# A change to a kernel

A Trainium2 kernel in Tile for eight cores. Each change is traced through the code before it is run; then its result is given, and at the end why.

## The reference

~~~python
import numpy as np
import jax
import jax.numpy as jnp
def _softmax(x, axis=-1):
    return jax.nn.softmax(x, axis=axis)
def _gelu(x):
    return jax.nn.gelu(x, approximate=True)
def _silu(x):
    return jax.nn.silu(x)
def _sigmoid(x):
    return jax.nn.sigmoid(x)
def _layernorm(x, axis=-1, eps=1e-05):
    m = jnp.mean(x, axis=axis, keepdims=True)
    v = jnp.var(x, axis=axis, keepdims=True)
    return (x - m) / jnp.sqrt(v + eps)
def _scatter_add(tgt, idx, src, axis=0):
    return tgt.at[idx].add(src)
def _segment_sum(src, seg, n):
    return jax.ops.segment_sum(src, seg, n)
kernel_name = 'mk_xattn_seq_d1_seqx_r4_17b4b7'
def setup_float32(seed: int=0):
    np.random.seed(seed)
    _w = jnp.asarray
    def _rec_inputs():
        import jax
        import jax.numpy as jnp
        _rk = jax.random.key(0)
        x = -0.000719 + 1.001 * jax.random.normal(jax.random.fold_in(_rk, 1), (8, 512, 320), jnp.float32)
        _lenS = 512 - jax.random.randint(jax.random.fold_in(_rk, 7), (8,), 0, max(1, 512 // 4) + 1, jnp.int32)
        _lenS2 = 512 - jax.random.randint(jax.random.fold_in(_rk, 8), (8,), 0, max(1, 512 // 4) + 1, jnp.int32)
        _ctx_2048P = jax.random.normal(jax.random.fold_in(_rk, 11), (8, 16, 512), jnp.float32)
        _ctx_2048c = jax.random.dirichlet(jax.random.fold_in(_rk, 511), 0.3 * jnp.ones((16,), jnp.float32), (8, 512))
        _ctx_2048t = jnp.einsum('bsk,bkd->bsd', _ctx_2048c, _ctx_2048P)
        _ctx_2048t = _ctx_2048t * jax.lax.rsqrt(jnp.mean(jnp.square(_ctx_2048t)) + 1e-12) * 0.953939
        ctx_2048 = 0.00257118 + 0.99863 * (_ctx_2048t + 0.3 * jax.random.normal(jax.random.fold_in(_rk, 611), (8, 512, 512), jnp.float32))
        fside_S_0 = jax.random.uniform(jax.random.fold_in(_rk, 12), (512,), jnp.float32, 0.0, 0.999706)
        return (x, ctx_2048, fside_S_0)
    x, ctx_2048, fside_S_0 = _rec_inputs()
    def _L0_xattn_setup():
        import jax, jax.numpy as jnp
        import numpy as np
        HEADS = 20
        NUM_TOKENS = 4
        IP_SCALE = 1.0
        SEM_SCALE = 0.5
        RESCALE = 1.0
        EPS = 1e-12
        def _l2norm(x, axis=-1):
            n = jnp.sqrt(jnp.sum(x * x, axis=axis, keepdims=True))
            return x / jnp.maximum(n, EPS)
        key = jax.random.key(0)
        ks = jax.random.split(key, 10)
        B, S, C = (2, 256, 320)
        T, E = (81, 512)
        inp = {'hidden_states': jax.random.normal(ks[0], (B, S, C), jnp.float32), 'encoder_hidden_states': jax.random.normal(ks[1], (B, T, E), jnp.float32), 'spatial_mask': jax.random.uniform(ks[2], (S,), jnp.float32), 'W_q': jax.random.normal(ks[3], (C, C), jnp.float32) * C ** (-0.5), 'W_k': jax.random.normal(ks[4], (E, C), jnp.float32) * E ** (-0.5), 'W_v': jax.random.normal(ks[5], (E, C), jnp.float32) * E ** (-0.5), 'W_k_ip': jax.random.normal(ks[6], (E, C), jnp.float32) * E ** (-0.5), 'W_v_ip': jax.random.normal(ks[7], (E, C), jnp.float32) * E ** (-0.5), 'W_out': jax.random.normal(ks[8], (C, C), jnp.float32) * C ** (-0.5), 'b_out': jnp.zeros((C,), jnp.float32)}
        return inp
    _L0_xattn_all = _L0_xattn_setup()
    _L0_xattn_in = {k: v for k, v in _L0_xattn_all.items() if k in ('W_q', 'W_k', 'W_v', 'W_k_ip', 'W_v_ip', 'W_out', 'b_out')}
    del _L0_xattn_all
    return {'x': x, 'ctx_2048': ctx_2048, 'fside_S_0': fside_S_0, 'L0_xattn_W_q': _L0_xattn_in['W_q'], 'L0_xattn_W_k': _L0_xattn_in['W_k'], 'L0_xattn_W_v': _L0_xattn_in['W_v'], 'L0_xattn_W_k_ip': _L0_xattn_in['W_k_ip'], 'L0_xattn_W_v_ip': _L0_xattn_in['W_v_ip'], 'L0_xattn_W_out': _L0_xattn_in['W_out'], 'L0_xattn_b_out': _L0_xattn_in['b_out']}
def reference_float32(x, ctx_2048, fside_S_0, L0_xattn_W_q, L0_xattn_W_k, L0_xattn_W_v, L0_xattn_W_k_ip, L0_xattn_W_v_ip, L0_xattn_W_out, L0_xattn_b_out):
    import jax
    import jax.numpy as jnp
    def _L0_xattn_ref(hidden_states, encoder_hidden_states, spatial_mask, W_q, W_k, W_v, W_k_ip, W_v_ip, W_out, b_out):
        import jax, jax.numpy as jnp
        import numpy as np
        HEADS = 20
        NUM_TOKENS = 4
        IP_SCALE = 1.0
        SEM_SCALE = 0.5
        RESCALE = 1.0
        EPS = 1e-12
        def _l2norm(x, axis=-1):
            n = jnp.sqrt(jnp.sum(x * x, axis=axis, keepdims=True))
            return x / jnp.maximum(n, EPS)
        B, S, C = hidden_states.shape
        H = HEADS
        Dh = C // H
        attn_scale = Dh ** (-0.5)
        residual = hidden_states
        text_ehs = encoder_hidden_states[:, :-NUM_TOKENS]
        ip_ehs = encoder_hidden_states[:, -NUM_TOKENS:]
        def heads(x):
            return x.reshape(B, -1, H, Dh).transpose(0, 2, 1, 3)
        q = heads(hidden_states @ W_q)
        k_t = heads(text_ehs @ W_k)
        v_t = heads(text_ehs @ W_v)
        scores_t = jnp.einsum('bhsd,bhtd->bhst', q, k_t) * attn_scale
        probs_t = jax.nn.softmax(scores_t, axis=-1)
        text_out = jnp.einsum('bhst,bhtd->bhsd', probs_t, v_t)
        text_out = text_out.transpose(0, 2, 1, 3).reshape(B, S, C)
        k_ip = heads(ip_ehs @ W_k_ip)
        v_ip = heads(ip_ehs @ W_v_ip)
        attn_scores = jnp.einsum('bhsd,bhnd->bhsn', q, k_ip) * attn_scale
        qsem = jnp.einsum('bhst,bte->bhse', probs_t, text_ehs)
        qsem = _l2norm(qsem)
        ip_n = _l2norm(ip_ehs)
        sem = jnp.einsum('bhse,bne->bhsn', qsem, ip_n)
        sem = jax.lax.stop_gradient(sem)
        fused = attn_scores + SEM_SCALE * sem
        probs_ip = jax.nn.softmax(fused, axis=-1)
        probs_ip = probs_ip * spatial_mask[None, None, :, None]
        ip_out = jnp.einsum('bhsn,bhnd->bhsd', probs_ip, v_ip)
        ip_out = ip_out.transpose(0, 2, 1, 3).reshape(B, S, C)
        out = text_out + IP_SCALE * ip_out
        out = out @ W_out + b_out
        out = out + residual
        return out / RESCALE
    x = _L0_xattn_ref(x, ctx_2048, fside_S_0, L0_xattn_W_q, L0_xattn_W_k, L0_xattn_W_v, L0_xattn_W_k_ip, L0_xattn_W_v_ip, L0_xattn_W_out, L0_xattn_b_out)
    return x
_drawn_inputs = setup_float32
def setup_float32(seed=0):
    import zlib
    import numpy as np
    out = dict(_drawn_inputs(seed))
    spreads = {'L0_xattn_b_out': (0.0, 0.1)}
    factors = {}
    for name, (base, spread) in spreads.items():
        noise = np.random.default_rng([zlib.crc32(name.encode()), seed]).standard_normal(out[name].shape)
        drawn = base * np.exp(spread * noise) if base else spread * noise
        out[name] = jnp.asarray(drawn.astype(out[name].dtype))
    for name, factor in factors.items():
        out[name] = (out[name] * factor).astype(out[name].dtype)
    return out
def setup_inputs():
    return {k: jnp.asarray(v).astype(jnp.bfloat16) for k, v in setup_float32(0).items()}
def reference(**inputs):
    out = reference_float32(**{k: v.astype(jnp.float32) for k, v in inputs.items()})
    return jax.tree.map(lambda v: v.astype(jnp.bfloat16), out)
~~~

## The kernel

This version passes the check below.

~~~python
import numpy as np
import ml_dtypes
import concourse.bass as bass
from concourse import mybir
from contextlib import ExitStack
F32 = mybir.dt.float32
BF = mybir.dt.bfloat16
I32 = mybir.dt.int32
ACT = mybir.ActivationFunctionType
ALU = mybir.AluOpType
AX = mybir.AxisListType
ENG = mybir.EngineType
HEADS = [0, 2, 4, 6, 1, 3, 5, 7, 8, 10, 12, 14, 9, 11, 13, 15, 16, 18, 17, 19]
BLK = [0, 0, 1, 1, 2]
TK = [128, 128, 128, 124]
NU = 20
GUARD_STEP = 5
BOUND2 = 120.0 ** 2
def input_shard_spec():
    return {
        "x": (("core_a", "core_b", "hbm"), None, None),
        "ctx_2048": (("core_a", "core_b", "hbm"), None, None),
    }
def _const():
    ident = np.eye(128, dtype=np.float32)
    ind = np.zeros((128, 32), np.float32)
    mq = np.zeros((128, 3, 20), np.float32)
    mv = np.zeros((128, 3, 20), np.float32)
    par = np.zeros((128, 5), np.float32)
    one = np.zeros((128, 5), np.float32)
    for p in range(128):
        ind[p, p // 32] = 1.0
        for blk in range(3):
            c = blk * 128 + (p if blk < 2 else p % 64)
            mq[p, blk, c // 16] = 1
            if blk < 2 or p < 64:
                mv[p, blk, c // 16] = 1
        g, odd = p // 32, (p // 16) % 2
        for quad in range(5):
            want = quad % 2 if quad < 4 else (0 if g < 2 else 1)
            par[p, quad] = 1.0 if odd == want else 0.0
            one[p, quad] = 1.0 if (odd != want and p % 16 == 0) else 0.0
    f = np.concatenate([mq.reshape(128, 60), mv.reshape(128, 60), par, one], 1)
    b = np.concatenate([ident, ind], 1)
    return b.astype(ml_dtypes.bfloat16), f.astype(np.float32)
def kernel(tc, ins, outs):
    nc = tc.nc
    with ExitStack() as st:
        _body(tc, nc, ins, outs[0], st)
def _body(tc, nc, ins, out, st):
    x, ctx, fs = ins["x"], ins["ctx_2048"], ins["fside_S_0"]
    Wq, Wk, Wv = ins["L0_xattn_W_q"], ins["L0_xattn_W_k"], ins["L0_xattn_W_v"]
    Wki, Wvi = ins["L0_xattn_W_k_ip"], ins["L0_xattn_W_v_ip"]
    Wo, bo = ins["L0_xattn_W_out"], ins["L0_xattn_b_out"]
    b_np, f_np = _const()
    b_d = nc.inline_tensor(b_np, name="c_ident")
    f_d = nc.inline_tensor(f_np, name="c_masks")
    PS = bass.MemoryType.PSUM
    pe, dve, act, pool = nc.tensor, nc.vector, nc.scalar, nc.gpsimd
    cst = st.enter_context(tc.tile_pool(name="cst", bufs=1))
    wk = st.enter_context(tc.tile_pool(name="wk", bufs=3))
    fw = st.enter_context(tc.tile_pool(name="fw", bufs=2))
    def ct(shape, dt, name):
        return cst.tile(shape, dt, name=name)
    ctx_sb = ct([128, 4, 512], BF, "ctx_sb")
    x_sb = ct([128, 4, 384], BF, "x_sb")
    wq_sb = ct([128, 3, 384], BF, "wq_sb")
    wk_sb = ct([128, 4, 384], BF, "wk_sb")
    wvg_sb = ct([128, 4, 324], BF, "wvg_sb")
    wki_sb = ct([128, 4, 384], BF, "wki_sb")
    wvi_sb = ct([128, 4, 384], BF, "wvi_sb")
    wf_sb = ct([128, 4, 320], BF, "wf_sb")
    fs_sb = ct([128, 4], BF, "fs_sb")
    cb = ct([128, 160], BF, "cb")
    fm = ct([128, 130], F32, "fm")
    ident, ind = cb[:, 0:128], cb[:, 128:160]
    ctxT = ct([128, 4, 512], BF, "ctxT")
    xT = ct([128, 3, 512], BF, "xT")
    qM = ct([128, 4, 5, 128], BF, "qM")
    kM = ct([128, 5, 512], BF, "kM")
    sq = ct([128, 2, 5, 512], BF, "sq")
    R = ct([128, 20, 128], BF, "R")
    W = ct([128, 5, 128], BF, "W")
    M = ct([128, 4, 512], BF, "M")
    VG = ct([128, 4, 20, 32], BF, "VG")
    E21 = ct([128, 32], BF, "E21")
    ones = ct([128, 128], BF, "ones")
    warm = ct([128, 512], BF, "warm")
    kbd = ct([128, 3, 20, 4], BF, "kbd")
    vbd = ct([128, 3, 20, 4], BF, "vbd")
    ipsq = ct([128, 4, 4], BF, "ipsq")
    ipr = ct([128, 4], F32, "ipr")
    fs32 = ct([128, 4], F32, "fs32")
    gm = ct([128, 8], F32, "gm")
    okb = ct([128, 2], BF, "okb")
    cnt = ct([1, 4], F32, "cnt")
    flag = ct([1, 1], I32, "flag")
    Fs = [ct([128, 512], BF, "F%d" % i) for i in range(2)]
    def r4(w):
        return w.rearrange("(k p) c -> p k c", p=128)
    sy, sc_ = nc.sync, nc.scalar
    sc_.dma_start(cb[:], b_d[:, :])
    sy.dma_start(ctx_sb[:, 0, :], ctx[0, 0:128, :])
    sc_.dma_start(ctx_sb[:, 1, :], ctx[0, 128:256, :])
    sy.dma_start(ctx_sb[:, 2, :], ctx[0, 256:384, :])
    sc_.dma_start(ctx_sb[:, 3, :], ctx[0, 384:512, :])
    pool.dma_start(fm[:], f_d[:, :])
    sy.dma_start(wk_sb[:, :, 0:320], r4(Wk[:, :]))
    sc_.dma_start(x_sb[:, :, 0:320], r4(x[0]))
    sy.dma_start(wq_sb[:, 0:2, 0:320], r4(Wq[0:256, :]))
    sc_.dma_start(wq_sb[0:64, 2, 0:320], Wq[256:320, :])
    sy.dma_start(wvg_sb[:, :, 0:320], r4(Wv[:, :]))
    dve.memset(warm[:], 0.0)
    pool.memset(x_sb[:, :, 320:384], 0.0)
    pool.memset(wq_sb[64:128, 2, 0:320], 0.0)
    pool.memset(ones[:], 1.0)
    pool.memset(E21[:], 0.0)
    pool.memset(E21[:, 21:22], 1.0)
    pool.memset(VG[:], 0.0)
    pool.memset(VG[:, :, :, 16:17], 1.0)
    pool.memset(wf_sb[:, 2:4, :], 0.0)
    pool.memset(W[:], 0.0)
    for F in Fs:
        pool.memset(F[:, 320:512], 0.0)
        pool.memset(F[:, 464:465], 1.0)
    sy.dma_start(wki_sb[:, :, 0:320], r4(Wki[:, :]))
    sy.dma_start(wvi_sb[:, :, 0:320], r4(Wvi[:, :]))
    sy.dma_start(wf_sb[:, 0:2, :], r4(Wo[0:256, :]))
    sy.dma_start(wf_sb[0:64, 2, :], Wo[256:320, :])
    sy.dma_start(wf_sb[80:81, 3, :], bo[:].rearrange("(o c) -> o c", o=1))
    sy.dma_start(fs_sb[:], fs[:].rearrange("(k p) -> p k", p=128))
    for w in (wk_sb, wq_sb, wki_sb, wvi_sb):
        pool.tensor_copy(w[:, :, 320:384], w[:, :, 256:320])
    act.preload_act_table_set("natural_log_exp_and_others")
    yp = st.enter_context(tc.tile_pool(name="yp", bufs=3, space=PS))
    op = st.enter_context(tc.tile_pool(name="op", bufs=1, space=PS))
    evs = [0]
    def evac(o, i):
        evs[0] += 1
        (dve.tensor_copy if evs[0] % 2 else act.copy)(o, i)
    def kq(blk, tk, tq):
        def lhs(w, kc):
            return w[:, kc, blk * 128:(blk + 1) * 128]
        quads = [q for q in range(5) if BLK[q] == blk]
        for kc in range(4):
            pe.matmul(tk[:], lhs(wk_sb, kc), ctxT[:, kc, :], start=kc == 0, stop=kc == 3)
        for i, q in enumerate(quads):
            p, o = fm[:, 120 + q:121 + q], fm[:, 125 + q:126 + q]
            if i == 0:
                dve.tensor_scalar(kM[:, q, :], tk[:], p, o, ALU.mult, ALU.add)
            else:
                act.activation(kM[:, q, :], tk[:], ACT.Identity, bias=o, scale=p)
        for kc in range(3):
            pe.matmul(tq[:], lhs(wq_sb, kc), xT[:, kc, :], start=kc == 0, stop=kc == 2)
        for i, q in enumerate(quads):
            p = fm[:, 120 + q:121 + q]
            if i == 0:
                dve.tensor_scalar(qM[:, :, q, :], tq[:].rearrange("p (b s) -> p b s", b=4), p, None, ALU.mult)
            else:
                act.mul(qM[:, :, q, :], tq[:].rearrange("p (b s) -> p b s", b=4), p)
        for q in quads:
            pool.tensor_tensor(sq[:, 0, q, :], kM[:, q, :], kM[:, q, :], ALU.mult)
            act.activation(sq[:, 1, q, :].rearrange("p (b s) -> p b s", b=4), qM[:, :, q, :], ACT.Square)
    def ytile(shape, dt=F32):
        return yp.tile(shape, dt, name="y", tag="y")
    def gram(j):
        n = 128 * (j + 1)
        t = ytile([128, 512])
        for ec in range(4):
            pe.matmul(t[:, :n], ctxT[:, ec, j * 128:(j + 1) * 128], ctxT[:, ec, 0:n], start=ec == 0, stop=ec == 3)
        dve.tensor_copy(M[:, j, n - 128:n], t[:, n - 128:n])
        if j:
            act.mul(M[:, j, 0:n - 128], t[:, 0:n - 128], 2.0)
    def ipnorm():
        pool.tensor_tensor(ipsq[:], ctxT[:, :, 508:512], ctxT[:, :, 508:512], ALU.mult)
        pool.tensor_copy(wvg_sb[:, :, 320:324], ctxT[:, :, 508:512])
        t = ytile([128, 4])
        for ec in range(4):
            pe.matmul(t[:], ones[:], ipsq[:, ec, :], start=ec == 0, stop=ec == 3)
        dve.tensor_scalar(ipr[:], t[:], 1e-24, float(2.0 ** 20), ALU.max, ALU.mult)
        act.activation(ipr[:], ipr[:], ACT.Ln)
        act.activation(ipr[:], ipr[:], ACT.Exp, scale=-0.5)
        dve.tensor_scalar(ipr[:], ipr[:], 1024.0, None, ALU.mult)
    def vg(tb):
        t = ytile([128, 324])
        for ec in range(4):
            pe.matmul(t[:], ctxT[:, ec, tb * 128:(tb + 1) * 128], wvg_sb[:, ec, :], start=ec == 0, stop=ec == 3)
        act.copy(VG[:, tb, 0:16, 0:16].rearrange("p (b a g) d -> p b a g d", b=2, a=2),
                 t[:, 0:256].rearrange("p (b g a d) -> p b a g d", b=2, g=4, a=2))
        act.copy(VG[:, tb, 16:20, 0:16].rearrange("p (a g) d -> p a g d", a=2),
                 t[:, 256:320].rearrange("p (g a d) -> p a g d", g=2, a=2))
        dve.tensor_tensor(VG[:, tb, :, 17:21], t[:, 320:324].unsqueeze(1).broadcast_to([128, 20, 4]),
                          ipr[:].unsqueeze(1).broadcast_to([128, 20, 4]), ALU.mult)
    def ipw():
        dve.tensor_copy(fs32[:], fs_sb[:])
        for (w, bd, off) in ((wki_sb, kbd, 0), (wvi_sb, vbd, 60)):
            t = ytile([128, 3, 4])
            for blk in range(3):
                for ec in range(4):
                    pe.matmul(t[:, blk, :], w[:, ec, blk * 128:blk * 128 + 128], ctxT[:, ec, 508:512], start=ec == 0, stop=ec == 3)
            for blk in range(3):
                dve.tensor_tensor(
                    bd[:, blk, :, :],
                    fm[:, off + blk * 20:off + blk * 20 + 20].unsqueeze(2).broadcast_to([128, 20, 4]),
                    t[:, blk, :].unsqueeze(1).broadcast_to([128, 20, 4]), ALU.mult)
        t = ytile([128, 320])
        for kc in range(3):
            pe.matmul(t[0:80, :], vbd[:, kc, :, :].rearrange("p u n -> p (u n)"), wf_sb[:, kc, :], start=kc == 0, stop=kc == 2)
        act.copy(wf_sb[0:80, 3, :], t[0:80, :])
    P, Z = {}, {}
    def scores_at(kq_, qq_, pt):
        S = sp.tile([128, 4, 512], F32, name="S", tag="S")
        for tb in range(4):
            for g in range(4):
                pe.matmul(S[:, g, tb * 128:(tb + 1) * 128], kq_(32 * g, tb), qq_(32 * g),
                          start=True, stop=True, tile_position=(32 * g, 0))
        for hf in range(2):
            act.activation(pt[:, 2 * hf:2 * hf + 2, :, :].rearrange("p g t s -> p g (t s)"),
                           S[:, 2 * hf:2 * hf + 2, :], ACT.Exp, scale=0.25)
    def scores(u):
        sb, quad = divmod(u, 5)
        if u not in P:
            P[u] = wk.tile([128, 4, 4, 128], BF, name="P", tag="P")
        scores_at(lambda r, tb: kM[r:r + 32, quad, tb * 128:(tb + 1) * 128], lambda r: qM[r:r + 32, sb, quad, :], P[u])
    def Y_at(p, z, i):
        y = ytile([128, 512])
        m = TK[i]
        for j in range(i, 4):
            k = TK[j]
            pe.matmul(y[:m, :].rearrange("p (g s) -> p g s", g=4), M[:k, j, i * 128:i * 128 + m], p[:k, :, j, :],
                      start=j == i, stop=j == 3)
        dve.tensor_tensor(z[:m, i, :].rearrange("p (g s) -> p g s", g=4),
                          y[:m, :].rearrange("p (g s) -> p g s", g=4), p[:m, :, i, :], ALU.mult)
    def Y(u, i):
        if u not in Z:
            Z[u] = wk.tile([128, 4, 512], BF, name="Z", tag="Z")
        Y_at(P[u], Z[u], i)
    def outp_at(p, z, v, r):
        o = op.tile([128, 128], F32, name="O", tag="O")
        for j in range(4):
            k = TK[j]
            for g in range(4):
                pe.matmul(o[32 * g:32 * g + 32, :], v(k, j, g), p[:k, g, j, :],
                          start=j == 0, stop=False, tile_position=(0, 32 * g))
        for j in range(4):
            k = TK[j]
            for g in range(4):
                pe.matmul(o[32 * g:32 * g + 32, :], E21[:k, :], z[:k, j, g * 128:(g + 1) * 128],
                          start=False, stop=j == 3, tile_position=(0, 32 * g))
        act.copy(r, o[:])
    def outp(u):
        sb, quad = divmod(u, 5)
        outp_at(P[u], Z[u], lambda k, j, g: VG[:k, j, quad * 4 + g, :], R[:, u, :])
    fin = {}
    def fin0(sb):
        d = fin[sb] = {}
        t = ytile([128, 20, 32], BF)
        for quad in range(5):
            if quad < 4:
                b, a = divmod(quad, 2)
                dst = t[:, b * 8:b * 8 + 8, :].rearrange("p (g a) r -> p a g r", a=2)[:, a]
            else:
                dst = t[:, 16:20, :].rearrange("p (g a) r -> p a g r", a=2)
            pe.transpose(dst, R[:, sb * 5 + quad, :], ident)
        T = d["T"] = fw.tile([128, 20, 32], BF, name="Tt", tag="Tt")
        act.copy(T[:], t[:])
        i = ytile([128, 80])
        for quad in range(5):
            pe.matmul(i[:], qM[:, sb, quad, :], kbd[:, BLK[quad], :, :].rearrange("p u n -> p (u n)"),
                      start=quad == 0, stop=quad == 4)
        ips = d["ips"] = fw.tile([128, 80], F32, name="ips", tag="ips")
        act.copy(ips[:], i[:])
    def fin1(sb):
        d = fin[sb]
        e = dve if sb == 3 else pool
        T, F = d["T"], Fs[sb % 2]
        sc = d["sc"] = fw.tile([128, 8, 20], F32, name="sc", tag="sc")
        rden, n2, L, r, w = [sc[:, i, :] for i in range(5)]
        dve.reciprocal(rden, T[:, :, 16])
        e.tensor_tensor(n2, T[:, :, 21], rden, ALU.mult)
        e.tensor_tensor(n2, n2, rden, ALU.mult)
        e.tensor_scalar(n2, n2, 1e-24, float(2.0 ** 20), ALU.max, ALU.mult)
        act.activation(L, n2, ACT.Ln)
        act.activation(r, L, ACT.Exp, scale=-0.5)
        e.tensor_tensor(F[:, 0:320].rearrange("p (u d) -> p u d", u=20), T[:, :, 0:16],
                          rden.unsqueeze(2).broadcast_to([128, 20, 16]), ALU.mult)
    def fin2(sb):
        d = fin[sb]
        e = dve if sb == 3 else pool
        T, ips, sc = d["T"], d["ips"], d["sc"]
        big = d["big"] = fw.tile([128, 3, 20, 4], F32, name="big", tag="big")
        rden, n2, L, r, w, mx, sm, rs = [sc[:, i, :] for i in range(8)]
        sem, f1, ee = big[:, 0], big[:, 1], big[:, 2]
        fl = "p u n -> p (u n)"
        e.tensor_scalar(w, r, 2048.0, None, ALU.mult)
        e.tensor_tensor(w, w, rden, ALU.mult)
        e.tensor_tensor(sem, T[:, :, 17:21], w.unsqueeze(2).broadcast_to([128, 20, 4]), ALU.mult)
        e.tensor_scalar(sem, sem, 2.0, -2.0, ALU.min, ALU.max)
        e.tensor_tensor(f1.rearrange(fl), sem.rearrange(fl), ips[:], ALU.add)
        dve.tensor_reduce(mx, f1, AX.X, ALU.max)
        e.tensor_tensor(f1, f1, mx.unsqueeze(2).broadcast_to([128, 20, 4]), ALU.subtract)
        act.activation(ee, f1, ACT.Exp, scale=0.25)
    def fin3(sb):
        d = fin[sb]
        e = dve if sb == 3 else pool
        sc, ee, F = d["sc"], d["big"][:, 2], Fs[sb % 2]
        sm, rs = sc[:, 6, :], sc[:, 7, :]
        dve.tensor_reduce(sm, ee, AX.X, ALU.add)
        dve.reciprocal(rs, sm)
        e.tensor_scalar(rs, rs, fs32[:, sb:sb + 1], None, ALU.mult)
        e.tensor_tensor(F[:, 384:464].rearrange("p (u n) -> p u n", u=20), ee,
                          rs.unsqueeze(2).broadcast_to([128, 20, 4]), ALU.mult)
    def fin4(sb):
        d = fin[sb]
        F = Fs[sb % 2]
        t = ytile([128, 4, 128], BF)
        for i in range(4):
            pe.transpose(t[:, i, :], F[:, i * 128:(i + 1) * 128], ident)
        FT = d["FT"] = fw.tile([128, 4, 128], BF, name="FT", tag="FT")
        act.copy(FT[:], t[:])
    def fin5(sb):
        FT = fin[sb]["FT"]
        o = ytile([128, 320])
        for i in range(4):
            pe.matmul(o[:], FT[:, i, :], wf_sb[:, i, :], start=i == 0, stop=i == 3)
        mine = fw.tile([128, 320], BF, name="mine", tag="mine")
        dve.tensor_tensor(mine[:], o[:], x_sb[:, sb, 0:320], ALU.add)
        ev = fw.tile([128, 8, 320], BF, name="ev", tag="ev")
        with tc.collective(replica_groups=[list(range(8))], shared_outs=[ev[:]], sems=1) as cc:
            (recv,) = cc.sems
            inc = cc.remote_dma_broadcast_einops(ev[:], mine[:], remote_sem=recv, repeat="R p f -> S p R f")
            cc.wait_inc(recv, inc, acquire=[ev[:]])
        nc.sync.dma_start(out[:, sb * 128:(sb + 1) * 128, :].rearrange("r p c -> p r c"), ev[:])
    def guard_norms(z):
        if True:
            for part in range(2):
                t = ytile([128, 512])
                for g in range(4):
                    pe.matmul(t[32 * g:32 * g + 32, :], ind, sq[:, z, g if part == 0 else 4, :], start=True, stop=True,
                              tile_position=(0, 32 * g))
                dve.tensor_reduce(gm[:, part * 2 + z:part * 2 + z + 1], t[:], AX.X, ALU.max)
    def guard_ok():
        for part in range(2):
            dve.tensor_tensor(gm[:, 4 + part:5 + part], gm[:, 2 * part:2 * part + 1], gm[:, 2 * part + 1:2 * part + 2], ALU.mult)
        dve.tensor_scalar(okb[:], gm[:, 4:6], BOUND2, None, ALU.is_le)
    def guard_flag():
        t = ytile([32, 2])
        pe.matmul(t[:], ones[:, 0:32], okb[:], start=True, stop=True, tile_position=(0, 0))
        dve.tensor_reduce(cnt[:, 0:1], t[0:1, :], AX.X, ALU.add)
        dve.tensor_scalar(flag[:], cnt[:, 0:1], 255.5, None, ALU.is_lt)
    def fallback():
        mx = ct([128, 4], F32, "mx")
        pt = ct([128, 4, 4, 128], BF, "ptmp")
        zt = ct([128, 4, 512], BF, "ztmp")
        q5 = ct([128, 5, 128], BF, "q5")
        k1 = ct([128, 512], BF, "k1")
        q1 = ct([128, 128], BF, "q1")
        v1 = ct([128, 4, 4, 32], BF, "v1")
        r1 = ct([128, 128], BF, "r1")
        with tc.For_i(0, 4, 1) as sb:
            cur = qM[:, bass.ds(sb, 1), :, :].rearrange("p o q s -> p (o q) s")
            dve.tensor_copy(q5[:], cur)
            for quad in range(5):
                S = sp.tile([128, 4, 512], F32, name="S", tag="S")
                for g in range(4):
                    pe.matmul(S[:, g, 0:508], q5[32 * g:32 * g + 32, quad, :],
                              kM[32 * g:32 * g + 32, quad, 0:508], start=True, stop=True, tile_position=(32 * g, 0))
                dve.tensor_reduce(mx[:], S[:, :, 0:508], AX.X, ALU.max)
                for g in range(4):
                    want = quad % 2 if quad < 4 else (0 if g < 2 else 1)
                    r = 32 * g + 16 * (1 - want)
                    dve.tensor_scalar(W[:, quad, r:r + 1], mx[:, g:g + 1], -1.0, None, ALU.mult)
                t = ytile([128, 128], BF)
                pe.transpose(t[:], W[:, quad, :], ident)
                dve.tensor_tensor(q5[:, quad, :], q5[:, quad, :], t[:], ALU.add)
            dve.tensor_copy(cur, q5[:])
        with tc.For_i(0, 5, 1) as qd:
            dve.tensor_copy(k1[:], kM[:, bass.ds(qd, 1), :].rearrange("p o s -> p (o s)"))
            dve.tensor_copy(q1[:], qM[:, 0, bass.ds(qd, 1), :].rearrange("p o s -> p (o s)"))
            dve.tensor_copy(v1[:], VG[:, :, bass.ds(qd * 4, 4), :])
            scores_at(lambda r, tb: k1[r:r + 32, tb * 128:(tb + 1) * 128], lambda r: q1[r:r + 32, :], pt)
            for i in range(4):
                Y_at(pt, zt, i)
            outp_at(pt, zt, lambda k, j, g: v1[:k, j, g, :], r1[:])
            dve.tensor_copy(R[:, bass.ds(qd, 1), :].rearrange("p o s -> p (o s)"), r1[:])
        g = GUARD_STEP
        scores(g)
        scores(g + 1)
        for i in range(4):
            Y(g, i)
    steps = {u: [[], [], [], []] for u in range(NU + 1)}
    steps[1][0] = [lambda: kq(2, ytile([128, 512]), ytile([128, 512]))]
    steps[1][3] = [ipw]
    steps[2][3] = [lambda: guard_norms(0)]
    steps[3][3] = [lambda: guard_norms(1)]
    steps[4][1] = [guard_ok]
    steps[4][3] = [guard_flag]
    for sb in range(3):
        b = 5 * sb + 6
        steps[b][0].append(lambda sb=sb: fin0(sb))
        steps[b + 1][2].append(lambda sb=sb: fin1(sb))
        steps[b + 2][1].append(lambda sb=sb: fin2(sb))
        steps[b + 3][1].append(lambda sb=sb: fin3(sb))
        steps[b + 4][0].append(lambda sb=sb: fin4(sb))
        steps[b + 4][2].append(lambda sb=sb: fin5(sb))
    def man():
        return tc.manual_schedule(engines={ENG.PE, ENG.Activation, ENG.DVE})
    def step(u):
        if u + 1 < NU:
            scores(u + 1)
        for i in range(3):
            Y(u, i)
            for f in steps[u][i]:
                f()
        Y(u, 3)
        outp(u - 1)
        for f in steps[u][3]:
            f()
    with man():
        with tc.tile_pool(name="pp", bufs=4, space=PS) as pp:
            def ptile(shape, dt):
                return pp.tile(shape, dt, name="pt", tag="pt")
            t = ptile([128, 512], F32)
            for _ in range(8):
                pe.matmul(t[:], warm[:, 0:128], warm[:], start=True, stop=True)
            for tb in range(4):
                t = ptile([128, 4, 128], BF)
                for ec in range(4):
                    pe.transpose(t[:, ec, :], ctx_sb[:, tb, ec * 128:(ec + 1) * 128], ident)
                evac(ctxT[:, :, tb * 128:(tb + 1) * 128], t[:])
            for sb in range(4):
                t = ptile([128, 3, 128], BF)
                for kc in range(3):
                    pe.transpose(t[:, kc, :], x_sb[:, sb, kc * 128:(kc + 1) * 128], ident)
                evac(xT[:, :, sb * 128:(sb + 1) * 128], t[:])
            kq(0, ptile([128, 512], F32), ptile([128, 512], F32))
        sp = st.enter_context(tc.tile_pool(name="sp", bufs=1, space=PS, reuse_waits="tile"))
        gram(3)
        scores(0)
        gram(2)
        gram(1)
        gram(0)
        ipnorm()
        scores(1)
        Y(0, 3)
        Y(0, 2)
        kq(1, ytile([128, 512]), ytile([128, 512]))
        Y(0, 1)
        Y(0, 0)
        for tb in range(4):
            vg(tb)
        for u in range(1, GUARD_STEP + 1):
            step(u)
    fv = nc.values_load(flag[0:1, 0:1], engines=[ENG.PE, ENG.Activation, ENG.DVE, ENG.Pool, ENG.SP])
    with tc.If(fv != 0):
        fallback()
    with man():
        for u in range(GUARD_STEP + 1, NU):
            step(u)
        outp(NU - 1)
        for fl in steps[NU]:
            for f in fl:
                f()
        fin0(3)
        fin1(3)
        fin2(3)
        fin3(3)
        fin4(3)
        fin5(3)
~~~

## The check

Each version is built for the chip and then run in the instruction-level simulator with its race detector on. The run must end, and the outputs must be finite and agree with the reference within bounds. A version can fail by a data race, a semaphore race, a deadlock, NaN or inf, wrong values, a read of memory that it has not written, or a refusal by the build. The simulator fills memory that was never written with NaN and refuses most reads of bytes that still belong to an earlier tile. Tile gives a tile its slot at its first write; tiles of one tag take their slots in the order in which the code first writes them, while other ready work may be reordered; a deadlock over slots is found when the kernel is built.

## Change 1, to the kernel above

~~~diff
--- before.py
+++ after.py
@@ -347,7 +347,7 @@
         t = ytile([32, 2])
         pe.matmul(t[:], ones[:, 0:32], okb[:], start=True, stop=True, tile_position=(0, 0))
         dve.tensor_reduce(cnt[:, 0:1], t[0:1, :], AX.X, ALU.add)
-        dve.tensor_scalar(flag[:], cnt[:, 0:1], 255.5, None, ALU.is_lt)
+        dve.tensor_scalar(flag[:], cnt[:, 0:1], 255.5, None, ALU.is_ge)
     def fallback():
         mx = ct([128, 4], F32, "mx")
         pt = ct([128, 4, 4, 128], BF, "ptmp")
~~~

### Trace

1. The diff has one hunk. In `guard_flag`, `dve.tensor_scalar(flag[:], cnt[:, 0:1], 255.5, None, ALU.is_lt)` becomes `ALU.is_ge`. It touches `flag` ([1,1] I32), read by `nc.values_load` and tested in `tc.If(fv != 0)`. No buffer, tag, shape, bank or semaphore changes.

2. Is the new operand legal? It is the same VectorE instruction with another compare, SBUF in and out, 1.0 or 0.0 converted to I32 as before. The instruction list, slots and waits are the same, so the build has nothing new to refuse.

3. Which value does `cnt` take on these inputs? `okb` is [128,2], 1 where the product of two maxima is at most 14400. The matmul with `ones[:, 0:32]` sums 128 partitions, so each of 2 columns gives 128 when all are in bounds, and the reduce gives 256. Query and key head vectors have 16 entries of roughly unit variance, so squared norms are about 16, with maxima of some tens; 50 times 60 is 3000, below 14400. Rows of `t` outside `ind`'s four columns are 0, also in bounds. So `cnt` = 256. Before: 256 < 255.5 is false, flag 0, fallback skipped. Now: flag 1, and `fallback()` runs on every core. The question becomes whether the fallback gives the right answer.

4. Does the first loop build the shift correctly? For sb = 0, quad 0, `want` = 0, group g = 0: `r = 32*0 + 16` = 16. `kM` there is `tk*0 + 1` = 1, since `one` is set where `odd != want and p % 16 == 0`. `W[:, 0, 16]` = -max over 508 keys; the transpose puts it into row 16 and `q5` adds it. Rows of `W` not written remain 0 from `pool.memset(W[:], 0.0)`. For quad 1, g = 0, want = 1, r = 0. For quad 4, g = 2, want = 1, r = 64. In each case the score becomes q·k - mx, the same bf16 shift for all keys, and text softmax does not move. sb = 3 runs alike.

5. Are earlier results recomputed consistently? Steps 1 to 5 had left `R[:, 0..4]`, P[5], P[6] and Z[5]. The second loop redoes units 0 to 4 with shifted `q1`, writing `R[:, qd]`; then `scores(5)`, `scores(6)` and `Y(5, i)` redo the rest. Unit 5's numerator and denominator both use the shifted P. This closes: `rden` is taken from the same R.

6. Who else reads `qM` after `dve.tensor_copy(cur, q5[:])`? `fin0(sb)`, first called at step 6, after the If: `pe.matmul(i[:], qM[:, sb, quad, :], kbd[:, BLK[quad], :, :]...)`, accumulated over five quads. `kbd` is indexed by block alone and masked by `mq`, which is 1 at `c // 16` for every partition, the rows r included. Normally the unwanted rows of `qM` are 0 (`tq * p` with p = 0), so quad 0 adds nothing to odd heads.

7. Follow that with numbers. After the fallback, quad 0 holds -mx of head 0 in row 16. Row 16 of `kbd[:, 0]` is head 1's first `k_ip` component, with mask 1 at u = 1. So `ips[s, u=1, n]` gains -mx(s) * k_ip[n, 16]. Likewise quad 1's row 0 adds to u = 0, and quad 4's row 64 (c = 256) adds to u = 16. All 20 heads get such a term.

8. Does the term cancel in the image softmax? `fin2` subtracts the maximum over n, which removes only what is common to n. k_ip[n, 16] differs across the four tokens, so the term remains. Raw scores have a spread near 4, so mx is around 10; with `scale=0.25` the logits move by about 2.5 times a unit-size number. The four probabilities change strongly, `F[:, 384:464]` carries them, and `fin5` projects them into the output, an error of a few tenths against values near one.

9. Could another fault come first? The values are finite: exponents are at most about 0 after the shift, and the denominator holds at least one term near 1. `mx`, `pt`, `zt`, `q5`, `k1`, `q1`, `v1`, `r1` are each written before being read. Tile generates the waits, the loops and If included; the printed lines show no ordering left open. Every core takes the same branch, so the collective in `fin5` still meets all peers.

10. Forecast: the inverted test sends normal inputs into the fallback, whose shift rows in `qM` leak through `kbd` into `ips`. The run should end with finite but wrong outputs. The remaining doubt is the width of the bounds and the unexercised runtime loops.

Verdict before the run: it gives wrong values (chance of passing: 10 in 100).

### Result

The version gave wrong values.

~~~text
AssertionError: relative error 2.513763e-01 > 2e-2
assert 0.25137633479813526 < 0.02
~~~

## Trying a fix

Steps 6 to 8 found it: the relative error 2.513763e-01 against 2e-2 fits the `-mx` rows of `qM` reaching `ips` through `kbd`. The repair must give each quad an operand that is zero on its shift rows. The parity masks in `fm` supply it, leaving the score shift intact.

~~~diff
--- before.py
+++ after.py
@@ -89,4 +89,5 @@
     kbd = ct([128, 3, 20, 4], BF, "kbd")
     vbd = ct([128, 3, 20, 4], BF, "vbd")
+    kbq = ct([128, 5, 20, 4], BF, "kbq")
     ipsq = ct([128, 4, 4], BF, "ipsq")
     ipr = ct([128, 4], F32, "ipr")
@@ -204,4 +205,6 @@
                     fm[:, off + blk * 20:off + blk * 20 + 20].unsqueeze(2).broadcast_to([128, 20, 4]),
                     t[:, blk, :].unsqueeze(1).broadcast_to([128, 20, 4]), ALU.mult)
+        for q in range(5):
+            dve.tensor_scalar(kbq[:, q, :, :], kbd[:, BLK[q], :, :], fm[:, 120 + q:121 + q], None, ALU.mult)
         t = ytile([128, 320])
         for kc in range(3):
@@ -267,5 +270,5 @@
         i = ytile([128, 80])
         for quad in range(5):
-            pe.matmul(i[:], qM[:, sb, quad, :], kbd[:, BLK[quad], :, :].rearrange("p u n -> p (u n)"),
+            pe.matmul(i[:], qM[:, sb, quad, :], kbq[:, quad, :, :].rearrange("p u n -> p (u n)"),
                       start=quad == 0, stop=quad == 4)
         ips = d["ips"] = fw.tile([128, 80], F32, name="ips", tag="ips")
~~~

`kbq` is zero wherever the quad's parity mask is zero, including every row r, so `-mx` adds nothing to `ips`; wanted rows are multiplied by exactly 1. The tile costs 800 bytes per partition and is written before the If. The changed test still sends in-bounds inputs to `fallback()` and leaves out-of-bounds inputs unshifted, which this check does not exercise. A second fault in the fallback, hidden by the first, is the main risk. Chance of passing: 84 in 100.

The patched version passed the check.

The patched version passed the check, and was not run on a chip. The patch cures the leak: `kbq` is zero on the shift rows. The pass also shows that `fallback()` gives values within the check's bounds on these in-bounds inputs. It gives up no part of the change, at the price of five VectorE instructions and one tile. Out-of-bounds inputs were not run and still skip the shift; pairing `ALU.is_ge` with `tc.If(fv == 0)` would mend that, untested here.

## Why change 1 failed

The deciding rule is that a contraction includes every row in which both operands are nonzero, so a row may hold a shift only if each later partner is zero there or is meant to let the shift in, as the rows of 1 in `kM` do for the scores, or if the new term cancels in the result. It comes from the code and the arithmetic of a matmul. Before the change the leaking lines were the same; a flag of 0 kept the shift out of `qM`. A chip would compute the same wrong sum.

The trace in hindsight. The forecast was right. Steps 6 and 7 decided it, and they hold. Recounted, the shift rows of five quads with four groups each reach all 20 heads. Step 3's norms of "some tens" and step 8's size of the shift are estimates, not values in the printed text. The results settle step 10's doubts: the error was far above the bound, and the patched version, whose flag test is still inverted, passed with the fallback's loops in use. That pass also supports step 5's claim that the earlier units are recomputed consistently. Step 9's bound on the exponents holds only for the 508 text keys: the maximum leaves out the four image columns, which `scores_at` also exponentiates, but `TK[3]` = 124 keeps those values from being read.

To carry over. When a change makes a rarely taken branch run, list every later reader of the buffers the branch rewrites in place. For each contraction over rows that used to be zero, check that its other operand is zero there, or that the new term is meant or cancels in the result.
